# A change to a kernel

A Trainium2 kernel in raw Bass. Each change is traced through the code before it is run; then its result is given, and at the end why.

## The inputs

From the reference program:

~~~python
kernel_name = 'mk_flamingo_gated_d1_seqx_r4_a90fb8'
~~~

The reference program's inputs, by name, type and shape:

~~~text
x: float32 [2, 1024, 256]
ctx_1024: float32 [2, 77, 256]
g_xattn: float32 [1]
g_ffn: float32 [1]
L0_xattn_Wq: float32 [256, 256]
L0_xattn_bq: float32 [256]
L0_xattn_Wk: float32 [256, 256]
L0_xattn_bk: float32 [256]
L0_xattn_Wv: float32 [256, 256]
L0_xattn_bv: float32 [256]
L0_xattn_Wo: float32 [256, 256]
L0_xattn_bo: float32 [256]
L0_ffn_Wg: float32 [256, 8]
L0_ffn_W1: float32 [8, 256, 512]
L0_ffn_W2: float32 [8, 256, 512]
L0_ffn_W3: float32 [8, 512, 256]
~~~

## The kernel

This version passes the check below. Parts that the changes do not touch are left out, as marked.

~~~python
from contextlib import ExitStack
import concourse.bass as bass
from concourse import mybir
P = 128
ALU = mybir.AluOpType
ACT = mybir.ActivationFunctionType
AX_X = mybir.AxisListType.X
F32 = mybir.dt.float32
BF16 = mybir.dt.bfloat16
I32 = mybir.dt.int32
U32 = mybir.dt.uint32
F32R = mybir.dt.float32r
def middle(t, low, high):
    return low <= t < high if isinstance(t, int) else True
def run_steps(eng, step, first, last):
    with eng.Fori(first // 2, last // 2) as i:
        for parity in range(2):
            step(i * 2 + parity, parity, i)
def flamingo_layer(nc, x, ctx, g_xattn, g_ffn, wq, bq, wk, bk, wv, bv, wo, bo, wg, w1, w2, w3, out):
    B, S, D = x.shape
    KEYS = ctx.shape[1]
    HD = 16
    HEADS = D // HD
    E, _, HID = w1.shape
    DK = D // P
    HK = HID // P
    T = B * S
    TT = T // P
    HEADS_HALF = P // HD
    FLAT = HEADS * KEYS
    PCH = -(-FLAT // P)
    VW = HD + 1
    BANK_HEADS = 6
    TOPK = 2
    SQ = 1.0 / float(HD) ** 0.5
    EPS = 1e-5
    META = 4
    ROW = D + META
    CAPACITY = T + P
    XS_ROWS = E * CAPACITY + P
    NT = T * TOPK // P + E - 1
    GROUPS = ((0, TT // 2), (TT // 2, TT))
    NG = len(GROUPS)
    NGT = max(b - a for a, b in GROUPS)
    READY = [-(-(b * P * TOPK - E * (P - 1)) // P) for _, b in GROUPS[:-1]] + [NT]
    COLS = max(b - a for a, b in zip([0] + READY, READY))
    LOOP_A = (6, 12)
    LOOP_E = ((NT - 1 - (NT - 1 - 10) // 2 * 2, NT - 1),)
    SCHEDULE = ([("A", t) for t in range(LOOP_A[0])] + [("loop A",) + LOOP_A, ("top", 0, 0), ("top", 0, 1), ("A", 12),
# ... lines 50 to 55 left out
    SPLIT = (2, 2 + 2 * E)
    PIECE = 512
    PIECES = 3 * DK * HID // PIECE
    AHEAD = list(SCHEDULE)
    AHEAD.remove(("A", TT + 2))
    AHEAD.insert(AHEAD.index(("A", TT + 1)) + 1, ("A", TT + 2))
    RANK_EXPERT_STEP = 2
    RANK_STEP = 12
    assert HID == PIECE and PIECES == 6 and HK * D == 2 * PIECE
    assert B == 2 and S % P == 0 and DK == 2 and HEADS == 16 and TT % 2 == 0 and NT % 2 == 1
    head0 = [c * P // KEYS for c in range(PCH)]
    heads_in = [min(c * P + P - 1, FLAT - 1) // KEYS - head0[c] + 1 for c in range(PCH)]
    SPAN = max(heads_in)
    xs = nc.dram_tensor("sorted_rows", (XS_ROWS, ROW), F32).ap()
    acc = nc.dram_tensor("accumulator", (T + P, D), F32).ap()
    vflat_dram = nc.dram_tensor("values_by_head", (B, PCH * P, VW), F32).ap()
    with ExitStack() as stack:
        def sb(name, shape, dt=F32):
            return stack.enter_context(nc.sbuf_tensor(name, shape, dt))
        def sem(name):
            return stack.enter_context(nc.semaphore(name))
        bank = [stack.enter_context(nc.psum_tensor(f"bank{i}", [P, 512], F32)) for i in range(6)]
        score_banks = stack.enter_context(nc.psum_tensor("score_banks", [P, 2, 512], F32))
        ident = sb("ident", [P, P])
        ones_f = sb("ones_f", [P, P])
        before_b = sb("before_b", [P, P], BF16)
        ones_b = sb("ones_b", [P, P], BF16)
        kmask = sb("kmask", [P, HEADS_HALF])
        vmask = sb("vmask", [P, PCH, SPAN])
        expert_step_c = sb("expert_step_c", [P, NG, E])
        desc = sb("desc", [P, E])
# ... lines 87 to 90 left out
        wqo_sb = sb("wqo_sb", [P, 2, DK, D])
        wq_sb, wo_sb = wqo_sb[:, 0, :, :], wqo_sb[:, 1, :, :]
        wg_sb = sb("wg_sb", [P, DK, E])
        bq_sb = sb("bq_sb", [P, DK])
        bk_sb = sb("bk_sb", [P, DK])
# ... lines 96 to 107 left out
        def setup_buffer(words, partitions=P):
            setup_at[0] -= words
            return low_area[0:partitions, setup_at[0]:setup_at[0] + words]
        ctx_sb = setup_buffer(B * D, KEYS).rearrange("p (b d) -> p b d", b=B)
        wk_sb, wv_sb = (setup_buffer(DK * D).rearrange("p (k n) -> p k n", k=DK) for _ in range(2))
        bv_sb = setup_buffer(D, KEYS)
        ctxT = setup_buffer(DK * B * KEYS).rearrange("p (k n) -> p k n", k=DK)
        kT = setup_buffer(DK * B * KEYS).rearrange("p (k n) -> p k n", k=DK)
        v_sb = setup_buffer(B * HEADS * VW, KEYS).rearrange("p (b h w) -> p b h w", b=B, h=HEADS)
        vflat = setup_buffer(B * PCH * VW).rearrange("p (b c w) -> p b c w", b=B, c=PCH)
        assert setup_at[0] >= 0
        kblock = low_area[:, (E - 1) * low_words:].rearrange("p (b m h k) -> p b m h k", b=B, m=DK, h=HEADS_HALF)
        vblock = sb("vblock", [P, B, PCH, SPAN, VW])
        rows = sb("rows", [P, TT, ROW])
        x_sb = x1 = rows[:, :, 0:D]
# ... lines 123 to 129 left out
        xn, o_sb = small_area[:, 0:D], small_area[:, D:2 * D]
        xnT, qT, oT = (small_area[:, a * D:(a + 1) * D].rearrange("p (k n) -> p k n", k=DK) for a in range(2, 5))
        negmax = sb("negmax", [P, 2, HEADS])
        probs = sb("probs", [P, PCH * P])
        shifted = probs[:, 0:FLAT]
        before = shifted[:, 0:P]
        st1 = shifted[:, P:P + 6 * TT].rearrange("p (t s) -> p t s", t=TT)
        desc_i, cap_base_i, tile_no_i, tile_128_i = (
            shifted[:, (2 + a) * P:(2 + a) * P + n].bitcast(I32) for a, n in enumerate((E, E, NT, TT)))
        probsT = sb("probsT", [P, PCH + DK, P])
        rden = sb("rden", [P, 2, HEADS])
        st2 = sb("st2", [P, 2, 6])
# ... lines 142 to 144 left out
        shift2 = sb("shift2", [P, 2])
        xg = sb("xg", [P, D])
        logits = sb("logits", [P, TT, E])
        best = [sb(f"best{c}", [P, NGT]) for c in range(TOPK)]
# ... lines 149 to 171 left out
        NV = NG * E
        past_area = probsT[:, :, :].rearrange("p c n -> p (c n)")[:, 2 * D:]
        weighted_area = low_area[:, E * low_words:]
        assert max(E * TT, COLS * NV) <= (PCH + DK) * P - 2 * D
        tile_expert = sb("tile_expert", [P, NT])
        tile_expert_i = sb("tile_expert_i", [P, NT], I32)
# ... lines 178 to 182 left out
        silu = wqo_sb[:, 0, :, :].rearrange("p k n -> p (k n)")
        h = probs[:, 2 * ROW:2 * ROW + HID]
        xt = probs[:, 0:2 * ROW].rearrange("p (a f) -> p a f", a=2)
        assert 2 * ROW + HID <= PCH * P
        y_sb = [probsT[:, c * DK:(c + 1) * DK, :].rearrange("p k n -> p (k n)") for c in range(2)]
        weight1 = sb("weight1", [P, 2])
        weight = sb("weight", [P, NT])
# ... lines 190 to 222 left out
        shifted_ready = sem("shifted_ready")
        probs_ready = sem("probs_ready")
        probsT_in_psum = sem("probsT_in_psum")
        probsT_ready = sem("probsT_ready")
        pv_in_psum = sem("pv_in_psum")
        rden_ready = sem("rden_ready")
        o_ready = sem("o_ready")
        oT_in_psum = sem("oT_in_psum")
        oT_ready = sem("oT_ready")
        attn_in_psum = sem("attn_in_psum")
        x1_ready = sem("x1_ready")
        st2_ready = sem("st2_ready")
# ... lines 235 to 239 left out
        acc_written = sem("acc_written")
        xg_ready = sem("xg_ready")
        logits_in_psum = sem("logits_in_psum")
        rstd2_ready = sem("rstd2_ready")
        rows_kept = sem("rows_kept")
        pv_bank_read = sem("pv_bank_read")
        stats1_ready = sem("stats1_ready")
        xn_scale_ready = sem("xn_scale_ready")
# ... lines 248 to 250 left out
        ranks_in_psum = sem("ranks_in_psum")
# ... lines 252 to 272 left out
        out_written = sem("out_written")
        bank_x, bank_o, bank_pv = bank[0], bank[1], bank[2]
        bank_p = [bank[3], bank[4]]
        scores_last = bank[5]
        logits_psum = bank_pv[:, HEADS * VW:HEADS * VW + E]
        ranks_psum = bank_pv[:, 512 - 2 * NGT * E:512].rearrange("p (a t e) -> p a t e", a=2, e=E)
        assert HEADS * VW + E <= 512 - 2 * NGT * E
        q_psum = bank_x[:, D:2 * D].rearrange("p (k n) -> p k n", k=DK)
        pv_psum = bank_pv[:, 0:HEADS * VW].rearrange("p (h w) -> p h w", h=HEADS)
        N_POOL_SETUP = [0]
        u_psum, v_psum = score_banks[:, 0, :], score_banks[:, 1, :]
        xT_psum, hT_psum, y_psum = scores_last[:, 0:D], bank_x[:, :], bank_o[:, 0:D]
        def bcast(ap, axis, n):
            shape = list(ap.shape)
            shape.insert(axis, n)
            return ap.unsqueeze(axis).to_broadcast(shape)
        def token_view(dram, b):
            return dram[b * S:(b + 1) * S, :].rearrange("(m p) d -> p m d", p=P)
        def tiles_of(tensor, b):
            return tensor[:, :, :].rearrange("p (m b) d -> p m b d", b=B)[:, :, b, :]
        def upper(ap):
            return ap.bitcast(BF16).rearrange("p (n two) -> p n two", two=2)[:, :, 1]
        def chunk_groups(t, g):
            if isinstance(t, int) and t > TT:
                return 3 * TT + t - TT
            return (t - 1) * 3 + g + 1
        block = stack.enter_context(nc.Block())
        @block.gpsimd
        def _(pool):
            def done(ins):
                N_POOL_SETUP[0] += 1
                ins.then_inc(pool_step, 1)
                pool.wait_ge(pool_step, N_POOL_SETUP[0])
            done(pool.memset(ones_f[:, :], 1.0))
            done(pool.affine_select(out=ident[:, :], in_=ones_f[:, :], compare_op=ALU.is_equal, fill=0.0,
                                    base=0, pattern=[[-1, P]], channel_multiplier=1))
            done(pool.affine_select(out=kmask[:, :], in_=ones_f[:, 0:HEADS_HALF], compare_op=ALU.is_ge, fill=0.0,
                                    base=0, pattern=[[-HD, HEADS_HALF]], channel_multiplier=1))
            done(pool.affine_select(out=kmask[:, :], in_=kmask[:, :], compare_op=ALU.is_ge, fill=0.0,
                                    base=HD - 1, pattern=[[HD, HEADS_HALF]], channel_multiplier=-1))
            for c in range(PCH):
                pool.affine_select(out=vmask[:, c, :], in_=ones_f[:, 0:SPAN], compare_op=ALU.is_ge, fill=0.0,
                                   base=c * P - KEYS * head0[c], pattern=[[-KEYS, SPAN]],
                                   channel_multiplier=1).then_inc(pool_step, 1)
            N_POOL_SETUP[0] += PCH
            pool.wait_ge(pool_step, N_POOL_SETUP[0])
            for c in range(PCH):
                pool.affine_select(out=vmask[:, c, :], in_=vmask[:, c, :], compare_op=ALU.is_ge, fill=0.0,
                                   base=KEYS * head0[c] + KEYS - 1 - c * P, pattern=[[KEYS, SPAN]],
                                   channel_multiplier=-1).then_inc(pool_step, 1)
            N_POOL_SETUP[0] += PCH
            pool.memset(probs[:, FLAT:PCH * P], 0.0).then_inc(pool_step, 1)
            pool.memset(scan_keep[:, :, :], 1.0).then_inc(pool_step, 1)
            pool.memset(expert_step_c[:, :, :], 1.0).then_inc(pool_step, 1)
# ... lines 327 to 348 left out
            def scale_x(t0, t1):
                var, std, shift = var1[:, t0:t1], rstd1[:, t0:t1], shift1[:, t0:t1]
                def scaled(ins):
                    scale_steps[0] += 1
                    ins.then_inc(xn_scale_ready, 1)
                    pool.wait_ge(xn_scale_ready, scale_steps[0])
                scaled(pool.tensor_tensor(var.unsqueeze(2), mv1[:, t0:t1, 1:2], eps[:, t0:t1].unsqueeze(2), ALU.add))
                scaled(pool.tensor_tensor(std, var, minus_half[:, t0:t1], ALU.pow))
                scaled(pool.tensor_tensor(shift.unsqueeze(2), mv1[:, t0:t1, 0:1], std.unsqueeze(2), ALU.mult))
                scaled(pool.tensor_scalar(shift, shift, -1.0, 0.0, ALU.mult, ALU.add))
            def normalise_x(t):
                if t >= 1:
                    pool.wait_ge(xnT_in_psum, t)
                pool.tensor_scalar(xn, x_sb[:, t, :], rstd1[:, t:t + 1], shift1[:, t:t + 1],
                                   ALU.mult, ALU.add).then_inc(xn_ready, 1)
            def residual(t):
                pool.tensor_tensor(x1[:, t, :], x_sb[:, t, :], bo_sb[:, :], ALU.add).then_inc(residual_ready, 1)
            def normalise_x1(t):
# ... lines 367 to 374 left out
                if t >= 1:
                    pool.wait_ge(probsT_in_psum, chunk_groups(t + 2, 2))
                pool.tensor_scalar(xg[:, :], x1[:, t, :], rstd2[:, p:p + 1], shift2[:, p:p + 1],
                                   ALU.mult, ALU.add).then_inc(xg_ready, 1)
            def keep_rows(t):
                p = t % 2
                pool.wait_ge(acc_written, 16 * (t + 1))
                pool.tensor_scalar(rows[:, t, 0:D], x1[:, t, :], rstd2[:, p:p + 1], shift2[:, p:p + 1],
                                   ALU.mult, ALU.add).then_inc(rows_kept, 1)
            def scatter(t):
                for c in range(TOPK):
                    pool.indirect_dma_start(
                        out=xs, out_offset=bass.IndirectOffsetOnAxis(ap=slot[c][:, t:t + 1].bitcast(U32), axis=0),
                        in_=rows[:, t, :], in_offset=None).then_inc(rows_scattered[0 if t < GROUPS[0][1] else 1], 16)
            def add_rows(j):
                pool.wait_ge(y_ready, j + 1)
                if j >= 1:
                    pool.wait_ge(y_added, j * 16)
                pool.indirect_dma_start(
                    out=acc, out_offset=bass.IndirectOffsetOnAxis(ap=ids[:, j:j + 1].bitcast(U32), axis=0),
                    in_=y_sb[j % 2], in_offset=None, compute_op=ALU.add).then_inc(y_added, 16)
            def load_high(e):
                if e >= 1:
                    pool.wait_ge(w_high_loaded, 16 * 3 * e)
                for w, at in ((w1[e], 0), (w2[e], 2), (w3[e], 4)):
                    pool.dma_start(wh_sb[:, e, at:at + 2, :].rearrange("p c n -> p (c n)").rearrange(
                        "p (k n) -> p k n", n=w.shape[1]), w.rearrange("(k p) n -> p k n", p=P)).then_inc(w_high_loaded, 16)
            def split_low(t):
                e, at = (t - SPLIT[0]) // 2, t % 2 * 3 + 2
                pool.wait_ge(w_high_loaded, 16 * 3 * (e + 1))
                pool.wait_ge(w_piece_loaded[2], (t - SPLIT[0] + 1) * 16)
                pool.tensor_tensor(wl_sb[:, e, at, :], w_piece[:, 2, :], wh_sb[:, e, at, :].bitcast(F32),
                                   ALU.subtract).then_inc(w_low_ready[2], 1)
# ... lines 408 to 420 left out
            for what, *at in AHEAD:
# ... lines 422 to 429 left out
                for t in steps:
                    if what in ("A", "loop A"):
# ... lines 432 to 445 left out
                        if SPLIT[0] <= t < SPLIT[1]:
                            split_low(t)
                        if t % 2 == 1 and (t + 1) // 2 < E:
                            load_high((t + 1) // 2)
                    n = 3 if what == "A" else 2
                    for u in to_scatter[:n]:
                        scatter(u)
                    del to_scatter[:n]
                    if what in ("E", "loop E") and t >= 1:
                        if t == 1:
                            pool.wait_ge(acc_written, 16 * (TT + 1))
                        add_rows(t - 1)
                if what == "slots" and at[1] == 1:
                    g = at[0]
                    pool.wait_ge(slots_ready, 2 * g + 2)
                    pool.wait_ge(rows_kept, GROUPS[g][1])
                    to_scatter += range(*GROUPS[g])
            assert not to_scatter
        @block.sync
        def _(sp):
# ... lines 466 to 472 left out
            for b in range(B):
                sp.dma_start(tiles_of(x_sb, b)[:, 1:, :], token_view(x_rows, b)[:, 1:, :]).then_inc(x_loaded[b], 16)
            for w, dst in ((wo, wo_sb), (wg, wg_sb[:, :, :])):
                sp.dma_start(dst, w.rearrange("(k p) n -> p k n", p=P)).then_inc(wo_loaded, 16)
            sp.wait_ge(v_ready, B + 1)
# ... lines 478 to 488 left out
            def store_x1(t):
                sp.wait_ge(x1_ready, t + 1)
                if t >= 1:
                    sp.wait_ge(acc_written, 16 * t)
                row = t % B * S + t // B * P
                sp.dma_start(acc[row:row + P, :], x1[:, t, :]).then_inc(acc_written, 16)
# ... lines 495 to 507 left out
            def load(j, parity, pair=None):
                if not isinstance(j, int) or j >= 2:
                    sp.wait_ge(xT_in_psum, j - 1)
                    sp.wait_ge(meta_ready, j - 1)
                row = sp.value_load(tile_row_i[0:1, bass.ds(j, 1)], min_val=0, max_val=XS_ROWS - P)
                sp.dma_start(xt[:, parity, :], xs[bass.ds(row, P), :]).then_inc(tile_loaded[parity], 16)
            sp.wait_ge(tables_ready, 1)
            sp.wait_ge(rows_scattered[0], 16 * TOPK * (GROUPS[0][1] - GROUPS[0][0]))
            sp.wait_ge(probsT_in_psum, 3 * TT)
            for j in range(2):
                load(j, j)
# ... lines 519 to 523 left out
            for j in range(2, READY[0]):
# ... lines 525 to 527 left out
                if j >= READY[0] - 3:
                    for e in range((j - READY[0] + 3) * 3, min((j - READY[0] + 4) * 3, E)):
                        n = sp.value_load(counts_i[0:1, e:e + 1], min_val=0, max_val=T)
                        sp.dma_start(xs[bass.ds(n + e * CAPACITY, P), :], pad_rows).then_inc(padding_written, 16)
# ... lines 532 to 543 left out
        def _(act):
            act.dma_start(bk_sb[:, :], bk.rearrange("(k p) -> p k", p=P), allow_slow_non_contiguous=True).then_inc(bk_loaded, 16)
            act.dma_start(bv_sb, bv.partition_broadcast(KEYS)).then_inc(bv_loaded, 16)
            act.dma_start(bq_sb[:, :], bq.rearrange("(k p) -> p k", p=P), allow_slow_non_contiguous=True).then_inc(bq_loaded, 16)
            act.dma_start(bo_sb[:, :], bo.partition_broadcast(P)).then_inc(bo_loaded, 16)
            act.dma_start(gates[:, 0:1], g_xattn.partition_broadcast(P)).then_inc(gates_loaded, 16)
# ... lines 550 to 552 left out
            def evacuate_xnT(t, parity):
                act.wait_ge(xnT_in_psum, t + 1)
                act.copy(xnT.rearrange("p k n -> p (k n)"), bank_x[:, 0:D]).then_inc(xnT_ready, 1)
            def bias_q(t):
                act.wait_ge(q_in_psum, t + 1)
                for k in range(DK):
                    ins = act.activation(qT[:, k, :], q_psum[:, k, :], ACT.Identity, bias=bq_sb[:, k:k + 1])
                ins.then_inc(q_ready, 1)
            def attention_step(t, parity, pair):
                other = 1 - parity
                if middle(t, 2, TT + 2):
                    act.wait_ge(oT_in_psum, t - 1)
                    act.copy(oT.rearrange("p k n -> p (k n)"), bank_o[:, 0:D]).then_inc(oT_ready, 1)
                if middle(t, 0, TT - 1):
                    evacuate_xnT(t + 1, other)
                for g in range(3):
                    of_probs = middle(t, 1, TT + 1)
                    if of_probs or (g == 2 and middle(t, 3, TT + 3)):
                        rows_too = g == 2 and middle(t, 3, TT + 3)
                        c0, c1 = 4 * g if of_probs else PCH, 4 * g + 4 if g < 2 or rows_too else PCH
                        act.wait_ge(probsT_in_psum, chunk_groups(t, g))
                        act.copy(probsT[:, c0:c1, :].rearrange("p k n -> p (k n)"),
                                 bank_p[(3 * other + g) % 2][:, (c0 - 4 * g) * P:(c1 - 4 * g) * P]).then_inc(probsT_ready, 1)
                if middle(t, 0, TT):
                    act.wait_ge(shifted_ready, t + 1)
                    act.activation(shifted, shifted, ACT.Exp, scale=SQ).then_inc(probs_ready, 1)
                if middle(t, 0, TT - 1):
                    bias_q(t + 1)
            evacuate_xnT(0, 0)
            act.wait_ge(bq_loaded, 16)
            bias_q(0)
            act.wait_ge(gates_loaded, 32)
            act.activation(tg[:, :], gates[:, :], ACT.Tanh).then_inc(tanh_ready, 1)
            def evacuate_xT(j, parity):
                act.wait_ge(xT_in_psum, j + 1)
                act.copy(xTh.rearrange("p k n -> p (k n)"), xT_psum).then_inc(xTh_ready, 1)
            def expert_step(j, parity, pair):
                other = 1 - parity
                if middle(j, 0, NT):
                    act.wait_ge(u_in_psum, j + 1)
                    if not isinstance(j, int) or j >= 1:
                        act.wait_ge(h_ready, j)
                    act.activation(silu, u_psum, ACT.Silu).then_inc(silu_ready, 1)
                if middle(j, 1, NT + 1):
                    act.wait_ge(hT_in_psum, j)
                    act.copy(hTh.rearrange("p k n -> p (k n)"), hT_psum).then_inc(hTh_ready, 1)
                if middle(j, 0, NT - 1):
                    evacuate_xT(j + 1, other)
                if middle(j, 1, NT + 1):
                    act.wait_ge(meta_ready, j)
                    act.wait_ge(y_in_psum, j)
                    if not isinstance(j, int) or j >= 3:
                        act.wait_ge(y_added, (j - 2) * 16)
                    act.activation(y_sb[other], y_psum, ACT.Copy, scale=weight[:, bass.ds(j - 1, 1)]).then_inc(y_ready, 1)
            def softmax_exp(g):
                act.wait_ge(gap_ready, g + 1)
                n = GROUPS[g][1] - GROUPS[g][0]
                act.activation(egap[:, 0:n], gap[:, 0:n], ACT.Exp).then_inc(egap_ready, 1)
            for what, *at in SCHEDULE:
                if what == "A":
                    attention_step(at[0], at[0] % 2, at[0] // 2)
                elif what == "loop A":
                    run_steps(act, attention_step, *at)
                elif what == "E":
                    if at[0] == 0:
                        evacuate_xT(0, 0)
                    expert_step(at[0], at[0] % 2, at[0] // 2)
                elif what == "loop E":
                    run_steps(act, expert_step, *at)
                elif what == "top" and at[1] == TOPK - 1:
                    softmax_exp(at[0])
        @block.tensor
        def _(pe):
            pe.wait_ge(pool_step, 2)
            pe.wait_ge(ctx_loaded, 16)
            for b in range(B):
                for k in range(DK):
                    at = (k * B + b) * KEYS
                    ins = pe.transpose(bank[0][:, at:at + KEYS], ctx_sb[:, b, k * P:(k + 1) * P], ident[0:KEYS, 0:KEYS])
            ins.then_inc(ctxT_in_psum, 1)
            pe.wait_ge(ctxT_ready, 1)
            pe.wait_ge(kv_weights_loaded, 32)
            for m in range(DK):
                for k in range(DK):
                    ins = pe.matmul(bank[1][:, m * B * KEYS:(m + 1) * B * KEYS], wk_sb[:, k, m * P:(m + 1) * P],
                                    ctxT[:, k, :], start=k == 0, stop=k == DK - 1)
            ins.then_inc(kT_in_psum, 1)
            for b in range(B):
                for k in range(DK):
                    ins = pe.matmul(bank[2][0:KEYS, b * D:(b + 1) * D], ctxT[:, k, b * KEYS:(b + 1) * KEYS],
                                    wv_sb[:, k, :], start=k == 0, stop=k == DK - 1)
            ins.then_inc(v_in_psum, 1)
            def transpose_xn(t, parity):
                pe.wait_ge(xn_ready, t + 1)
                for k in range(DK):
                    ins = pe.transpose(bank_x[:, k * P:(k + 1) * P], xn[:, k * P:(k + 1) * P], ident[:, :])
                ins.then_inc(xnT_in_psum, 1)
            def project_q(t, parity):
                pe.wait_ge(xnT_ready, t + 1)
                for m in range(DK):
                    for k in range(DK):
                        ins = pe.matmul(q_psum[:, m, :], wq_sb[:, k, m * P:(m + 1) * P], xnT[:, k, :],
                                        start=k == 0, stop=k == DK - 1)
                ins.then_inc(q_in_psum, 1)
            def rank_products(g):
                n = GROUPS[g][1] - GROUPS[g][0]
                pe.wait_ge(sel_ready, g + 1)
                for a, w in ((0, before_b), (1, ones_b)):
                    ins = pe.matmul(ranks_psum[:, a, 0:n, :], w[:, :], sel[:, 0:n, :].rearrange("p t e -> p (t e)"),
                                    start=True, stop=True)
                ins.then_inc(ranks_in_psum, 1)
            def attention_step(t, parity, pair):
                other = 1 - parity
                if middle(t, 0, TT):
                    pe.wait_ge(q_ready, t + 1)
                    if middle(t, 1, TT):
                        pe.wait_ge(shifted_ready, t)
                    for m, h0, h1 in ((0, 0, 6), (0, 6, 8), (1, 8, 12), (1, 12, 16)):
                        target = scores_last if h0 // BANK_HEADS == 2 else score_banks[:, h0 // BANK_HEADS, :]
                        at = h0 % BANK_HEADS * KEYS
                        half0 = m * HEADS_HALF
                        ins = pe.matmul(target[:, at:at + (h1 - h0) * KEYS], qT[:, m, :],
                                        kblock[:, parity, m, h0 - half0:h1 - half0, :].rearrange("p h k -> p (h k)"),
                                        start=True, stop=True)
                    ins.then_inc(scores_in_psum, 1)
                if middle(t, 2, TT + 2):
                    pe.wait_ge(o_ready, t - 1)
                    if middle(t, 3, TT + 2) and not (isinstance(t, int) and t < 3):
                        pe.wait_ge(x1_ready, t - 2)
                    for k in range(DK):
                        ins = pe.transpose(bank_o[:, k * P:(k + 1) * P], o_sb[:, k * P:(k + 1) * P], ident[:, :])
                    ins.then_inc(oT_in_psum, 1)
                if middle(t, 0, TT - 1):
                    transpose_xn(t + 1, other)
                if middle(t, 1, TT + 1):
                    pe.wait_ge(probs_ready, t)
                for g in range(3):
                    if g == 2 and middle(t, 2, TT + 2):
                        pe.wait_ge(oT_ready, t - 1)
                        for k in range(DK):
                            ins = pe.matmul(bank_o[:, D:2 * D], oT[:, k, :], wo_sb[:, k, :],
                                            start=k == 0, stop=k == DK - 1)
                        ins.then_inc(attn_in_psum, 1)
                    of_probs = middle(t, 1, TT + 1)
                    of_rows = g == 2 and middle(t, 3, TT + 3)
                    if of_probs or of_rows:
                        if middle(t, 2, TT + 3) or g == 2:
                            pe.wait_ge(probsT_ready, chunk_groups(t, g) - 2)
                        target = bank_p[(3 * other + g) % 2]
                        for c in range(4 * g, min(4 * g + 4, PCH)):
                            if of_probs:
                                ins = pe.transpose(target[:, (c % 4) * P:(c % 4 + 1) * P],
                                                   probs[:, c * P:(c + 1) * P], ident[:, :])
                        if of_rows:
                            pe.wait_ge(xg_ready, t - 2)
                            for k in range(DK):
                                at = (PCH + k) % 4 * P
                                ins = pe.transpose(target[:, at:at + P], xg[:, k * P:(k + 1) * P], ident[:, :])
                        ins.then_inc(probsT_in_psum, 1)
                if middle(t, 0, TT - 1):
                    project_q(t + 1, other)
                if middle(t, 1, TT + 3):
                    if middle(t, 2, TT + 3):
                        pe.wait_ge(pv_bank_read, t - 1)
                    if middle(t, 3, TT + 3):
                        pe.wait_ge(probsT_ready, chunk_groups(t, 2))
                        for k in range(DK):
                            ins = pe.matmul(logits_psum, probsT[:, PCH + k, :], wg_sb[:, k, :],
                                            start=k == 0, stop=k == DK - 1)
                        if isinstance(t, int) and t > TT:
                            ins.then_inc(pv_in_psum, 1)
                    if isinstance(t, int) and t == RANK_STEP:
                        rank_products(0)
                    if middle(t, 1, TT + 1):
                        pe.wait_ge(probsT_ready, t * 3)
                        for c in range(PCH):
                            ins = pe.matmul(bank_pv[:, head0[c] * VW:(head0[c] + heads_in[c]) * VW], probsT[:, c, :],
                                            vblock[:, other, c, 0:heads_in[c], :].rearrange("p s w -> p (s w)"),
                                            start=c == 0, stop=c == PCH - 1, skip_group_check=True)
                        ins.then_inc(pv_in_psum, 1)
            pe.wait_ge(kT_ready, 1)
            pe.wait_ge(v_ready, B)
            transpose_xn(0, 0)
            pe.wait_ge(wq_loaded, 16)
            project_q(0, 0)
            pe.wait_ge(wo_loaded, 32)
            pe.wait_ge(blocks_ready, 2 * B)
            def transpose_x(j, parity):
                pe.wait_ge(tile_loaded[parity], (j // 2) * 16 + 16)
                for k in range(DK):
                    ins = pe.transpose(xT_psum[:, k * P:(k + 1) * P], xt[:, parity, k * P:(k + 1) * P], ident[:, :])
                ins.then_inc(xT_in_psum, 1)
            wh_upper = wh_sb[:, :, :, :].bitcast(BF16).rearrange("p e c (n two) -> p e c n two", two=2)
            def products(psum, high, low, e, piece0, finished, low_ready=None, count=None):
                chunks = high.shape[1]
                width = psum.shape[1]
                at = [(piece0 + k * width // PIECE, k * width % PIECE) for k in range(chunks)]
                for k, (c, n) in enumerate(at):
                    pe.matmul(psum, high[:, k, :], wh_sb[:, bass.ds(e, 1), c, n:n + width], start=k == 0, stop=False)
                for k, (c, n) in enumerate(at):
                    pe.matmul(psum, upper(high[:, k, :]), wl_sb[:, bass.ds(e, 1), c, n:n + width], start=False, stop=False)
                if low_ready is not None:
                    pe.wait_ge(low_ready, count)
                for k, (c, n) in enumerate(at):
                    ins = pe.matmul(psum, low[:, k, :], wh_upper[:, bass.ds(e, 1), c, n:n + width, 1],
                                    start=False, stop=k == chunks - 1)
                ins.then_inc(finished, 1)
            def expert_of(j):
                return pe.value_load(tile_expert_i[0:1, bass.ds(j, 1)], min_val=0, max_val=E - 1)
            def expert_step(j, parity, e, e_before):
                other = 1 - parity
                e_next = None
                if middle(j, 0, NT):
                    pe.wait_ge(xTl_ready, j + 1)
                    products(u_psum, xTh, xTl, e, 0, u_in_psum)
                if middle(j, 1, NT + 1):
                    if isinstance(j, int) and j == NT:
                        pe.wait_ge(h_ready, NT)
                    for k in range(HK):
                        ins = pe.transpose(hT_psum[:, k * P:(k + 1) * P], h[:, k * P:(k + 1) * P], ident[:, :])
                    ins.then_inc(hT_in_psum, 1)
                if middle(j, 0, NT):
                    products(v_psum, xTh, xTl, e, 2, v2_in_psum)
                if isinstance(j, int) and j == RANK_EXPERT_STEP:
                    pe.wait_ge(pv_bank_read, TT + 2)
                    rank_products(1)
                if middle(j, 0, NT - 1):
                    e_next = expert_of(j + 1)
                    transpose_x(j + 1, other)
                if middle(j, 1, NT + 1):
                    if not isinstance(j, int) or j >= 2:
                        pe.wait_ge(y_ready, j - 1)
                    pe.wait_ge(hTh_ready, j)
                    products(y_psum, hTh, hTl, e_before, 4, y_in_psum, hTl_ready, j)
                return e_next
            e_before = e = None
            for what, *at in SCHEDULE:
                if what == "A":
                    if at[0] == 1:
                        pe.wait_ge(blocks_ready, 3 * B)
                    attention_step(at[0], at[0] % 2, at[0] // 2)
                elif what == "loop A":
                    run_steps(pe, attention_step, *at)
                elif what == "E":
                    if at[0] == 0:
                        pe.wait_ge(tables_ready, 1)
                        for k in range(3):
                            pe.wait_ge(w_low_ready[k], 2 * E)
                        pe.wait_ge(shifted_ready, TT)
                        transpose_x(0, 0)
                        e = expert_of(0)
                    if at[0] == 1:
                        pe.wait_ge(x1_ready, TT)
                    if at[0] == READY[0] - 1:
                        pe.wait_ge(tables_ready, 2)
                    e_before, e = e, expert_step(at[0], at[0] % 2, e, e_before)
                elif what == "loop E":
                    kept = [pe.alloc_register(f"expert_kept{i}") for i in range(2)]
                    for reg, value in zip(kept, (e_before, e)):
                        pe.reg_mov(reg, value)
                    def kept_expert(i):
                        return bass.RuntimeValue.of_register_unchecked(kept[i]).with_bounds(min_val=0, max_val=E - 1)
                    with pe.Fori(at[0] // 2, at[1] // 2) as i:
                        e_before, e = kept_expert(0), kept_expert(1)
                        for parity in range(2):
                            e_before, e = e, expert_step(i * 2 + parity, parity, e, e_before)
                        for reg, value in zip(kept, (e_before, e)):
                            pe.reg_mov(reg, value)
                    e_before, e = kept_expert(0), kept_expert(1)
        @block.vector
        def _(dve):
            steps = [0]
            def done(ins):
                steps[0] += 1
                ins.then_inc(dve_step, 1)
                dve.wait_ge(dve_step, steps[0])
            dve.memset(v_sb[:, :, :, HD:VW], 1.0).then_inc(v_ready, 1)
            dve.memset(vflat[:, :, :, :], 0.0).then_inc(vflat_cleared, 1)
            def stats_x(tiles):
                for t in tiles:
                    ins = dve.bn_stats(st1[:, t, :], x_sb[:, t, :])
                return ins
            def mean_variance(t0, t1):
                for t in range(t0, t1):
                    ins = dve.bn_aggr(mv1[:, t, :], st1[:, t, :])
                ins.then_inc(stats1_ready, 1)
            dve.wait_ge(x_first_loaded, 16 * B)
            done(stats_x(range(B)))
            mean_variance(0, B)
            dve.wait_ge(bk_loaded, 16)
            dve.wait_ge(kT_in_psum, 1)
            for m in range(DK):
                ins = dve.tensor_scalar(kT[:, m, :], bank[1][:, m * B * KEYS:(m + 1) * B * KEYS], bk_sb[:, m:m + 1],
                                        None, ALU.add)
            ins.then_inc(kT_ready, 1)
            dve.wait_ge(x_loaded[0], 16)
            stats_x(range(B, TT, B))
            dve.wait_ge(kT_ready, 1)
            dve.wait_ge(v_in_psum, 1)
            dve.wait_ge(bv_loaded, 16)
            for b in range(B):
                dve.tensor_tensor(v_sb[:, b, :, 0:HD], bank[2][0:KEYS, b * D:(b + 1) * D].rearrange("p (h d) -> p h d", h=HEADS),
                                  bv_sb[:, :].rearrange("p (h d) -> p h d", h=HEADS), ALU.add).then_inc(v_ready, 1)
            dve.wait_ge(pool_step, N_POOL_SETUP[0])
            for b in range(B):
                for m in range(DK):
                    dve.tensor_tensor(kblock[:, b, m, :, :], bcast(kT[:, m, b * KEYS:(b + 1) * KEYS], 1, HEADS_HALF),
                                      bcast(kmask[:, :], 2, KEYS), ALU.mult).then_inc(blocks_ready, 1)
            dve.wait_ge(x_loaded[1], 16)
            done(stats_x(range(B + 1, TT, B)))
            mean_variance(B, TT)
            def value_blocks():
                dve.wait_ge(vflat_loaded, 32 * B)
                for b in range(B):
                    dve.tensor_tensor(vblock[:, b], bcast(vflat[:, b, :, :], 2, SPAN),
                                      bcast(vmask[:, :, :], 3, VW), ALU.mult).then_inc(blocks_ready, 1)
            dve.wait_ge(tanh_ready, 1)
            def attention_step(t, parity, pair):
                other = 1 - parity
                if middle(t, 3, TT + 3):
                    dve.wait_ge(st2_ready, t - 2)
                if middle(t, 5, TT + 3):
                    dve.wait_ge(rstd2_ready, (t - 4) * 3)
                if middle(t, 2, TT + 2):
                    dve.wait_ge(pv_in_psum, t - 1)
                    dve.reciprocal(rden[:, parity:parity + 1, :],
                                   pv_psum[:, :, HD:VW].rearrange("p h o -> p o h")).then_inc(rden_ready, 1)
                if middle(t, 3, TT + 3):
                    dve.bn_aggr(mv2[:, other, :], st2[:, other, :]).then_inc(stats_ready, 1)
                if middle(t, 2, TT + 2):
                    dve.wait_ge(rden_ready, t - 1)
                    dve.tensor_tensor(o_sb.rearrange("p (h d) -> p h d", h=HEADS), pv_psum[:, :, 0:HD],
                                      bcast(rden[:, parity, :], 2, HD), ALU.mult).then_inc(o_ready, 1)
                if middle(t, 2, TT + 4):
                    if not middle(t, 2, TT + 2):
                        dve.wait_ge(pv_in_psum, t - 1)
                    if isinstance(t, int) and t == RANK_STEP + 1:
                        copy_ranks(0)
                    if middle(t, 4, TT + 4):
                        dve.tensor_copy(logits[:, bass.ds(t - 4, 1), :], logits_psum.unsqueeze(1)).then_inc(pv_bank_read, 1)
                    else:
                        dve.engine_nop().then_inc(pv_bank_read, 1)
                if middle(t, 0, TT):
                    dve.wait_ge(scores_in_psum, t + 1)
# ... lines 897 to 899 left out
                    nm2 = negmax[:, parity, 2 * BANK_HEADS:HEADS]
                    dve.tensor_reduce(nm01, s01, AX_X, ALU.max, negate=True)
                    dve.tensor_reduce(nm2, s2, AX_X, ALU.max, negate=True).then_inc(max_ready, 1)
                    dve.wait_ge(max_ready, t + 1)
                    if middle(t, 1, TT):
                        dve.wait_ge(probsT_in_psum, t * 3)
                    cut = 2 * BANK_HEADS * KEYS
                    for b in range(2):
# ... lines 908 to 912 left out
                if middle(t, 2, TT + 2):
                    dve.wait_ge(attn_in_psum, t - 1)
                    dve.wait_ge(residual_ready, t)
                    dve.scalar_tensor_tensor(out=x1[:, bass.ds(t - 2, 1), :], in0=bank_o[:, D:2 * D].unsqueeze(1),
                                             scalar=tg[:, 0:1], in1=x1[:, bass.ds(t - 2, 1), :],
                                             op0=ALU.mult, op1=ALU.add).then_inc(x1_ready, 1)
# ... lines 919 to 926 left out
            def split_low(t, parity, pair, k):
                if k == 0:
                    dve.wait_ge(w_high_loaded, pair * 16 * 3)
                dve.wait_ge(w_piece_loaded[k], (t - SPLIT[0] + 1) * 16)
                at = bass.ds(pair - 1, 1)
                dve.tensor_tensor(wl_sb[:, at, 3 * parity + k, :], w_piece[:, k, :].unsqueeze(1),
                                  wh_sb[:, at, 3 * parity + k, :].bitcast(F32), ALU.subtract).then_inc(w_low_ready[k], 1)
            def top(g, c):
# ... lines 935 to 938 left out
                if c == 0:
                    dve.wait_ge(pv_bank_read, t1 + 2)
                done(dve.tensor_reduce(best[c][:, 0:n], source, AX_X, ALU.max))
                done(dve.tensor_tensor(tmp, source, bcast(best[c][:, 0:n], 2, E), ALU.is_equal))
# ... lines 943 to 951 left out
            def copy_ranks(g):
                n = GROUPS[g][1] - GROUPS[g][0]
                dve.wait_ge(ranks_in_psum, g + 1)
                done(dve.tensor_copy(ranks[:, :, 0:n, :], ranks_psum[:, :, 0:n, :]))
# ... lines 956 to 981 left out
            def weights(g):
                t0, t1 = GROUPS[g]
                n = t1 - t0
                kept = rows[:, t0:t1, :]
                dve.wait_ge(egap_ready, g + 1)
                done(dve.tensor_scalar(esum[:, 0:n], egap[:, 0:n], 1.0, None, ALU.add))
                done(dve.reciprocal(p1[:, 0:n], esum[:, 0:n]))
                done(dve.tensor_scalar(p1g[:, 0:n], p1[:, 0:n], tg[:, 1:2], None, ALU.mult))
                done(dve.tensor_tensor(kept[:, :, D + 3:D + 4], p1g[:, 0:n].unsqueeze(2), egap[:, 0:n].unsqueeze(2), ALU.mult))
                dve.tensor_tensor(kept[:, :, D + 2:D + 3], p1g[:, 0:n].unsqueeze(2), kept[:, :, D + 3:D + 4], ALU.subtract)
                done(dve.tensor_scalar(kept[:, :, D + 1:D + 2], key[0][:, 0:n].unsqueeze(2), -1.0, float(E), ALU.mult, ALU.add))
                dve.engine_nop().then_inc(slots_ready, 1)
# ... lines 994 to 1044 left out
            def meta(j, parity):
                dve.wait_ge(tile_loaded[parity], (j // 2) * 16 + 16)
                dve.tensor_scalar(weight1[:, parity:parity + 1], xt[:, parity, D + 1:D + 2], tile_expert[:, bass.ds(j, 1)],
                                  xt[:, parity, D + 2:D + 3], ALU.is_equal, ALU.mult).then_inc(weight1_ready, 1)
                dve.wait_ge(weight1_ready, j + 1)
                dve.tensor_tensor(weight[:, bass.ds(j, 1)], weight1[:, parity:parity + 1], xt[:, parity, D + 3:D + 4], ALU.add)
                dve.tensor_copy(ids[:, bass.ds(j, 1)], xt[:, parity, D:D + 1].bitcast(I32)).then_inc(meta_ready, 1)
            def low_xT(j, parity):
                dve.wait_ge(xTh_ready, j + 1)
                dve.tensor_tensor(xTl.rearrange("p k n -> p (k n)"), xT_psum,
                                  xTh.rearrange("p k n -> p (k n)").bitcast(F32),
                                  ALU.subtract).then_inc(xTl_ready, 1)
            def expert_step(j, parity, pair):
                other = 1 - parity
                if middle(j, 0, NT):
                    if isinstance(j, int) and j == 0:
                        dve.wait_ge(probs_ready, TT)
                    meta(j, parity)
                if middle(j, 1, NT + 1):
# ... lines 1064 to 1071 left out
                if middle(j, 0, NT - 1):
                    low_xT(j + 1, other)
            for what, *at in AHEAD:
                if what == "A":
# ... lines 1076 to 1092 left out
_INS = ['x', 'ctx_1024', 'g_xattn', 'g_ffn', 'L0_xattn_Wq', 'L0_xattn_bq', 'L0_xattn_Wk', 'L0_xattn_bk', 'L0_xattn_Wv',
        'L0_xattn_bv', 'L0_xattn_Wo', 'L0_xattn_bo', 'L0_ffn_Wg', 'L0_ffn_W1', 'L0_ffn_W2', 'L0_ffn_W3']
_OUTS = [((2, 1024, 256), 'float32')]
def kernel(**inputs):
# ... lines 1097 to 1102 left out
    for name in _INS:
        a = _np.ascontiguousarray(inputs[name])
        arrays[f"in_{name}_dram"] = a
        args.append(nc.dram_tensor(f"in_{name}_dram", a.shape, _mybir.dt.from_np(a.dtype), kind="ExternalInput").ap())
    for i, (shape, dtype) in enumerate(_OUTS):
        dt = _mybir.dt.from_np(_np.dtype(dtype))
        args.append(nc.dram_tensor(f"out_{i}_dram", shape, dt, kind="ExternalOutput").ap())
    flamingo_layer(nc, *args)
    r = _run(nc, [arrays], core_ids=[0])
    got = tuple(r.results[0][f"out_{i}_dram"] for i in range(len(_OUTS)))
    return got[0]
~~~

## The check

Each version is built for the chip and then run in the instruction-level simulator with its race detector on. The run must end, and the outputs must be finite and agree with the reference within bounds. A version can fail by a data race, a semaphore race, a deadlock, NaN or inf, wrong values, a read of memory that it has not written, or a refusal by the build. The simulator fills memory that was never written with NaN and refuses most reads of bytes that still belong to an earlier tile. The race detector takes semaphore waits and drains, with what follows from them, as order. Queue order serves between TensorE's matmuls and transposes, except in the row-tile case below; on another engine it does not order a compute instruction's write after an earlier compute instruction's read, whatever the distance. It also counts as data races, when nothing orders them, two engines on one PSUM bank and 32-partition quadrant, reads included; two matmuls from different row tiles of one tiling mode into one bank and quadrant; and two Pool instructions in which different Q7 cores both read or both write the same 16 partitions, the cores being counted from each operand's start partition. A wait on an engine's compute instruction covers its earlier compute instructions. Most reads of SBUF or PSUM bytes last written under another tensor's name are refused, padding included.

## Change 1, to the kernel above

~~~diff
--- before.py
+++ after.py
@@ -684,52 +684,62 @@
                     ins.then_inc(oT_in_psum, 1)
                 if middle(t, 0, TT - 1):
                     transpose_xn(t + 1, other)
-                if middle(t, 1, TT + 1):
-                    pe.wait_ge(probs_ready, t)
-                for g in range(3):
-                    if g == 2 and middle(t, 2, TT + 2):
-                        pe.wait_ge(oT_ready, t - 1)
-                        for k in range(DK):
-                            ins = pe.matmul(bank_o[:, D:2 * D], oT[:, k, :], wo_sb[:, k, :],
-                                            start=k == 0, stop=k == DK - 1)
-                        ins.then_inc(attn_in_psum, 1)
-                    of_probs = middle(t, 1, TT + 1)
-                    of_rows = g == 2 and middle(t, 3, TT + 3)
-                    if of_probs or of_rows:
-                        if middle(t, 2, TT + 3) or g == 2:
-                            pe.wait_ge(probsT_ready, chunk_groups(t, g) - 2)
-                        target = bank_p[(3 * other + g) % 2]
-                        for c in range(4 * g, min(4 * g + 4, PCH)):
-                            if of_probs:
-                                ins = pe.transpose(target[:, (c % 4) * P:(c % 4 + 1) * P],
-                                                   probs[:, c * P:(c + 1) * P], ident[:, :])
-                        if of_rows:
-                            pe.wait_ge(xg_ready, t - 2)
-                            for k in range(DK):
-                                at = (PCH + k) % 4 * P
-                                ins = pe.transpose(target[:, at:at + P], xg[:, k * P:(k + 1) * P], ident[:, :])
-                        ins.then_inc(probsT_in_psum, 1)
+                transpose_group(t, other, 0)
+                transpose_group(t, other, 1)
+                values(t, other, 0, 4)
+                transpose_group(t, other, 2)
+                if middle(t, 2, TT + 2):
+                    pe.wait_ge(oT_ready, t - 1)
+                    for k in range(DK):
+                        ins = pe.matmul(bank_o[:, D:2 * D], oT[:, k, :], wo_sb[:, k, :],
+                                        start=k == 0, stop=k == DK - 1)
+                    ins.then_inc(attn_in_psum, 1)
+                values(t, other, 4, 8)
                 if middle(t, 0, TT - 1):
                     project_q(t + 1, other)
-                if middle(t, 1, TT + 3):
-                    if middle(t, 2, TT + 3):
+                values(t, other, 8, PCH)
+                if isinstance(t, int) and t == RANK_STEP:
+                    rank_products(0)
+                if middle(t, 3, TT + 3):
+                    pe.wait_ge(probsT_ready, chunk_groups(t, 2))
+                    if not middle(t, 1, TT + 1):
                         pe.wait_ge(pv_bank_read, t - 1)
-                    if middle(t, 3, TT + 3):
-                        pe.wait_ge(probsT_ready, chunk_groups(t, 2))
-                        for k in range(DK):
-                            ins = pe.matmul(logits_psum, probsT[:, PCH + k, :], wg_sb[:, k, :],
-                                            start=k == 0, stop=k == DK - 1)
-                        if isinstance(t, int) and t > TT:
-                            ins.then_inc(pv_in_psum, 1)
-                    if isinstance(t, int) and t == RANK_STEP:
-                        rank_products(0)
-                    if middle(t, 1, TT + 1):
-                        pe.wait_ge(probsT_ready, t * 3)
-                        for c in range(PCH):
-                            ins = pe.matmul(bank_pv[:, head0[c] * VW:(head0[c] + heads_in[c]) * VW], probsT[:, c, :],
-                                            vblock[:, other, c, 0:heads_in[c], :].rearrange("p s w -> p (s w)"),
-                                            start=c == 0, stop=c == PCH - 1, skip_group_check=True)
-                        ins.then_inc(pv_in_psum, 1)
+                    for k in range(DK):
+                        ins = pe.matmul(logits_psum, probsT[:, PCH + k, :], wg_sb[:, k, :],
+                                        start=k == 0, stop=k == DK - 1)
+                    ins.then_inc(pv_in_psum, 1)
+            def transpose_group(t, other, g):
+                of_probs = middle(t, 1, TT + 1)
+                of_rows = g == 2 and middle(t, 3, TT + 3)
+                if not (of_probs or of_rows):
+                    return
+                if of_probs and g == 0:
+                    pe.wait_ge(probs_ready, t)
+                if middle(t, 2, TT + 3) or g == 2:
+                    pe.wait_ge(probsT_ready, chunk_groups(t, g) - 2)
+                target = bank_p[(3 * other + g) % 2]
+                for c in range(4 * g, min(4 * g + 4, PCH)):
+                    if of_probs:
+                        ins = pe.transpose(target[:, (c % 4) * P:(c % 4 + 1) * P],
+                                           probs[:, c * P:(c + 1) * P], ident[:, :])
+                if of_rows:
+                    pe.wait_ge(xg_ready, t - 2)
+                    for k in range(DK):
+                        at = (PCH + k) % 4 * P
+                        ins = pe.transpose(target[:, at:at + P], xg[:, k * P:(k + 1) * P], ident[:, :])
+                ins.then_inc(probsT_in_psum, 1)
+            def values(t, other, c0, c1):
+                if not middle(t, 1, TT + 1):
+                    return
+                if c0 == 0 and middle(t, 2, TT + 1):
+                    pe.wait_ge(pv_bank_read, t - 1)
+                pe.wait_ge(probsT_ready, chunk_groups(t, (c1 - 1) // 4))
+                for c in range(c0, c1):
+                    ins = pe.matmul(bank_pv[:, head0[c] * VW:(head0[c] + heads_in[c]) * VW], probsT[:, c, :],
+                                    vblock[:, other, c, 0:heads_in[c], :].rearrange("p s w -> p (s w)"),
+                                    start=c == 0, stop=c == PCH - 1, skip_group_check=True)
+                if c1 == PCH and not middle(t, 3, TT + 3):
+                    ins.then_inc(pv_in_psum, 1)
             pe.wait_ge(kT_ready, 1)
             pe.wait_ge(v_ready, B)
             transpose_xn(0, 0)
~~~

### Trace

1. The diff, in order.
 - The `probs_ready` wait moves from ahead of the group loop into `transpose_group`, under `of_probs and g == 0`.
 - The `for g in range(3)` loop becomes three calls of `transpose_group` (probs, xg, `bank_p`, `probsT_in_psum`).
 - The Wo product (`oT`, `bank_o[:, D:2 * D]`, `attn_in_psum`) moves from before group 2 to after it.
 - The value product into `bank_pv` is cut into chunks 0..4, 4..8, 8..PCH, spread between groups, the Wo product and `project_q`.
 - `rank_products(0)` now follows the value product, and the logits product comes last.
 - The `pv_bank_read` wait moves to the first value piece, or to the logits for late t. `pv_in_psum` moves to whichever product is last.

2. Sizes. B=2, S=1024, P=128 give T=2048 and TT=16. The ACT copy of group 2 with rows ends at chunk 12 and `probsT` has PCH+DK chunks, with DK=2, so PCH=10. The pieces are c=0..3, 4..7, 8..9. The wait `chunk_groups(t, (c1 - 1) // 4)` uses groups 0, 1, 2 for c1=4, 8, 10. ACT's group g copies chunks from 4g, so each piece waits for the copy that fills it.

3. Which names exist when called? `transpose_group` and `values` are defined after `attention_step` but in the same enclosing function, and the schedule loop calling them comes later. `ins` is local to each and assigned before `then_inc`: group 2 at t=17 has `of_probs` false, so it takes `ins` from the xg transposes.

4. Count of `pv_in_psum`. At t=1,2 `middle(t, 3, TT + 3)` is false, so `values` increments at c1==PCH: 1, 2. At t=3..16 only the logits increment: 3..16. In the loop over t=6..11 `middle` gives True for a runtime t, so again only the logits increment. At t=17,18 the logits give 17, 18. One per step, as before. DVE step t waits for t-1, its last at t=19 for 18. This closes by the numbers.

5. Does that increment still cover the values? It sits on the logits matmul, issued after all value pieces of the step. The Trainium skill, on the tensor engine, states that matmuls start and complete in program order, so the value sums of step t have landed when the count reaches t.

6. Does PE write `bank_pv` while DVE reads it? DVE step t reads `pv_psum` twice and perhaps ranks and logits, then increments `pv_bank_read` to t-1. PE step 2: `values(2, 1, 0, 4)` waits for 1 before c=0. A middle trip, t=8: waits for 7, before all three pieces and the logits. t=16: `middle(16, 2, 17)` holds, waits for 15. t=17: `values` returns, and `not middle(17, 1, 17)` gives the wait for 16 before logits. t=18 waits for 17. In the runtime loop the logits have no wait of their own, but the first value piece has it. At t=1 the bank's earlier user is the setup V product; `pe.wait_ge(blocks_ready, 3 * B)` covers DVE's later block instructions and so its reads of `bank[2]`.

7. Written bits. `start=c == 0` clears the bits of the whole bank, and c=1..9 accumulate where heads overlap. Does anything with `start` hit `bank_pv` between pieces? Group 2 writes `bank_p`, Wo writes `bank_o`, `project_q` writes `bank_x`. None is `bank[2]`. Rank and logits products start after c=9 stopped. Their start clears bits and leaves the value data, as the skill's PSUM page describes; columns are disjoint by `assert HEADS * VW + E <= 512 - 2 * NGT * E`. The next step's c=0 clears the bits again, so no stale accumulation.

8. Is `probsT` overwritten too soon? ACT's group g copy of step t+1 waits for the matching PE transposes of step t+1, which follow every value and logits matmul of step t in PE order. The rows chunks 10 and 11 are filled in group 2, and logits wait for `chunk_groups(t, 2)`. No early overwrite.

9. `bank_p` reuse. Step 8: other=1, groups use banks 1, 0, 1. Group 2 waits for count 24-2=22, which is group 0 of the step. Group 1 waits for 23-2=21, group 2 of step 7. At t=17 the count is 49 and the bank 0; its former user is group 47, and the wait is 47. The ACT reads finish first.

10. Deadlock from the earlier `pv_bank_read` wait? PE step t holds at the first value piece until DVE reaches its increment in step t. Before it, DVE waits for `st2_ready` t-2, `rstd2_ready` (t-4)*3, `pv_in_psum` t-1, its own `rden_ready` t-1, and at t=13 `ranks_in_psum` 1. These come from step t-1 or earlier, except `rden_ready`, which DVE's own `reciprocal` raises just before. DVE's waits on this step's `probsT_in_psum` t*3 and `attn_in_psum` t-1 stand after its increment. PE had also already waited for `o_ready` t-1, just before that increment. No cycle here.

11. Deadlock from Wo after group 2? Group 2 waits for `xg_ready` t-2, tile t-3. That x1 tile comes from DVE step t-1, needing `attn_in_psum` t-2 from PE step t-1. Pool's xg write of tile t-3 waits for `chunk_groups(t - 1, 2)`, also step t-1. The head of `normalise_x1` and part of Pool's step are left out; the printed `scatter`, `keep_rows` and `split_low` show no need of this step's Wo product. ACT copied `oT` ahead of its groups, so the `oT_ready` wait is met.

12. Who used group 2's count as proof that Wo had finished? `x1_ready` depends on `attn_in_psum` itself. SP's `probsT_in_psum, 3 * TT` protects `probs`, read on PE only by transposes. `oT` is rewritten after `oT_in_psum` of the following step, later in PE order. The next `bank_o` transposes wait for `x1_ready` t-2, so DVE's read of the upper half has ended.

13. Rank products at t=12, an unrolled step. `sel_ready` 1 is waited for after `pv_bank_read` 11, as before, and `tops` stand ahead of A 12 in the schedule. Ranks precede `pv_in_psum` 12, and DVE step 13 copies them before its own `pv_bank_read` 12. `rank_products(1)` waits for `pv_bank_read` 18, the final count.

14. `bank_x`: `project_q(t + 1)` still waits for `xnT_ready`, and ACT's `bias_q` reads only after `q_in_psum`. The value pieces moved ahead of it write `bank_pv`, so there is no new bank pair. The DVE tables' use of `past_area` over `probsT` is in left-out lines; any wait on `pv_in_psum` 16 still covers all value reads.

15. Weighing: no fault was found. The riskiest new access is the early first value piece into `bank_pv`, against DVE's reads of the step before; `pe.wait_ge(pv_bank_read, t - 1)` under `c0 == 0` closes it. Remaining doubt lies in the left-out Pool and table lines. The forecast is a pass.

Verdict before the run: it passes the check (chance of passing: 88 in 100).

### Result

The version passed the check.

## Why change 1 passed

A near version failed with a data race:

~~~text
PsumBankConflict: PSUM bank conflict (core 0): DVE READ(bank2) and the earlier PE WRITE(bank2) both use PSUM bank 2, partitions 0-31, and nothing orders them: the earlier instruction is PE instruction #474 and engine DVE is only synchronized with PE instructions through #472.
Prior Instruction I-2157 :  PE Matmult out=[dt.float32@bank2_set+448:[[512, 128], [1, 64]]] in=[dt.bfloat16@sel_set:[[64, 128], [1, 64]], dt.bfloat16@ones_b_set:[[128, 128], [1, 128]]] start_tensor_calc=True stop_tensor_calc=True tile_size=(128, 128) tile_position=(0, 0)  update:S[ranks_in_psum]++1
[cut]
~~~

From that version to this one:

~~~diff
--- before.py
+++ after.py
@@ -699,4 +699,6 @@
                     project_q(t + 1, other)
                 values(t, other, 8, PCH)
+                if isinstance(t, int) and t == RANK_STEP:
+                    rank_products(0)
                 if middle(t, 3, TT + 3):
                     pe.wait_ge(probsT_ready, chunk_groups(t, 2))
@@ -707,6 +709,4 @@
                                         start=k == 0, stop=k == DK - 1)
                     ins.then_inc(pv_in_psum, 1)
-                if isinstance(t, int) and t == RANK_STEP:
-                    rank_products(0)
             def transpose_group(t, other, g):
                 of_probs = middle(t, 1, TT + 1)
~~~

The place most easily broken is `bank_pv` at step 12, where the value, rank and logits products all write PSUM bank 2. DVE step 13 waits `pv_in_psum` 12 and then reads `pv_psum` in `dve.reciprocal`, before `copy_ranks(0)` waits `ranks_in_psum`. So, with that order of waits, `pv_in_psum` 12 must cover the last matmul into that bank. Here `rank_products(0)` stands after `values(t, other, 8, PCH)` and before the logits, whose `ins.then_inc(pv_in_psum, 1)` covers it. The first kernel placed it before the value product that signalled.

In the near version `rank_products(0)` came after that increment. DVE was "only synchronized with PE instructions through #472", while #474 is the `ones_b` rank product at column 448. The blocked read is likely the `reciprocal` of step 13; the message names only a DVE read of bank 2.

The rule comes from the message and the check: two engines on one bank and quadrant need an order even at disjoint columns, and a wait covers only the signalled instruction and earlier ones. The Trainium skill's PSUM page reports the same collision as a hardware error on trn2.

The reverse direction is held by `pe.wait_ge(pv_bank_read, t - 1)` ahead of the first value piece.

The trace in hindsight. The forecast was right. Step 13 decided it: "Ranks precede `pv_in_psum` 12", with `copy_ranks(0)` ahead of `pv_bank_read` 12. Steps 4 to 6 supply the rest: one increment per step for t=1..18, on the last product, and the wait for t-1 before any new write. Step 15 named the reverse direction as the riskiest, which is also a real edge. Steps 11 and 14 rested partly on left-out Pool and table lines; the pass settles both for the simulator.

To carry over. When matmul groups that share a PSUM bank are reordered, check that the waits ahead of the reader's first read cover every write into that bank that does not itself wait for that read, including one-off products at a single step with their own semaphore.
